# Multi-layer attention decoder chain with feed-forward blocks and a gated scan

A Trainium2 kernel in Tile, and a series of changes to it. Each change is traced through the code, then its result is given.

The kernel keeps 16 batches of 100 tokens in four SBUF tiles `xs[g]` and passes them through self-attention, cross-attention to a context, feed-forward blocks and a recurrent scan. Most matmul operands are split into a high and a low F32R part; TensorE writes the products to PSUM banks tagged `sc`, `mm`, `o` and `h` and the transposes to those tagged `tp`; ScalarE and VectorE evacuate them, and ScalarE, VectorE and GpSimd share the splitting. A `Flow` queue of Python generators interleaves the preparation of later batches and groups with the current one, one step per `tick`, and so fixes the order in which instructions are traced. `later` delays transposes and value products by a number of steps, and value tiles rotate through `turn`. The scheduler derives waits from that traced order and from the release of tile slots.

## The inputs

The reference program's inputs, by name, type and shape:

~~~text
x: float32 [16, 100, 256]
ctx_1024: float32 [16, 361, 256]
L0_xattn_sa_q_W: float32 [256, 256]
L0_xattn_sa_q_b: float32 [256]
L0_xattn_sa_k_W: float32 [256, 256]
L0_xattn_sa_k_b: float32 [256]
L0_xattn_sa_v_W: float32 [256, 256]
L0_xattn_sa_v_b: float32 [256]
L0_xattn_ca_q_W: float32 [256, 256]
L0_xattn_ca_q_b: float32 [256]
L0_xattn_ca_k_W: float32 [256, 256]
L0_xattn_ca_k_b: float32 [256]
L0_xattn_ca_v_W: float32 [256, 256]
L0_xattn_ca_v_b: float32 [256]
L0_xattn_m_Wq: float32 [16, 16, 256]
L0_xattn_m_bq: float32 [16, 16]
L0_xattn_m_Wk: float32 [16, 16, 256]
L0_xattn_m_bk: float32 [16, 16]
L0_xattn_m_Wv: float32 [16, 16, 256]
L0_xattn_m_bv: float32 [16, 16]
L0_xattn_m_Wo: float32 [256, 256]
L0_xattn_m_bo: float32 [256]
L0_xattn_c_Wq: float32 [16, 16, 256]
L0_xattn_c_bq: float32 [16, 16]
L0_xattn_c_Wk: float32 [16, 16, 256]
L0_xattn_c_bk: float32 [16, 16]
L0_xattn_c_Wv: float32 [16, 16, 256]
L0_xattn_c_bv: float32 [16, 16]
L0_xattn_c_Wo: float32 [256, 256]
L0_xattn_c_bo: float32 [256]
L0_xattn_ff_W1: float32 [1024, 256]
L0_xattn_ff_b1: float32 [1024]
L0_xattn_ff_W2: float32 [256, 1024]
L0_xattn_ff_b2: float32 [256]
L0_xattn_ln1_g: float32 [256]
L0_xattn_ln1_b: float32 [256]
L0_xattn_ln2_g: float32 [256]
L0_xattn_ln2_b: float32 [256]
L0_xattn_ln3_g: float32 [256]
L0_xattn_ln3_b: float32 [256]
L1_xattn_sa_wq: float32 [256, 256]
L1_xattn_sa_wk: float32 [256, 256]
L1_xattn_sa_wv: float32 [256, 256]
L1_xattn_sa_wo: float32 [256, 256]
L1_xattn_samlp_wg: float32 [256, 1024]
L1_xattn_samlp_wu: float32 [256, 1024]
L1_xattn_samlp_wd: float32 [1024, 256]
L1_xattn_ca_wq: float32 [256, 256]
L1_xattn_ca_wk: float32 [256, 256]
L1_xattn_ca_wv: float32 [256, 256]
L1_xattn_ca_wo: float32 [256, 256]
L1_xattn_camlp_wg: float32 [256, 1024]
L1_xattn_camlp_wu: float32 [256, 1024]
L1_xattn_camlp_wd: float32 [1024, 256]
L2_xattn_norm1_scale: float32 [256]
L2_xattn_norm2_scale: float32 [256]
L2_xattn_Wq: float32 [256, 256]
L2_xattn_bq: float32 [256]
L2_xattn_Wk: float32 [256, 256]
L2_xattn_bk: float32 [256]
L2_xattn_Wv: float32 [256, 256]
L2_xattn_bv: float32 [256]
L2_xattn_Wz: float32 [256, 256]
L2_xattn_bz: float32 [256]
L2_xattn_Wgz: float32 [256, 256]
L2_xattn_bgz: float32 [256]
L2_xattn_Wgh: float32 [256, 256]
L2_xattn_bgh: float32 [256]
L2_xattn_Wg1: float32 [256, 64]
L2_xattn_bg1: float32 [64]
L2_xattn_Wg2: float32 [64, 256]
L2_xattn_bg2: float32 [256]
L2_xattn_Wgc1: float32 [256, 64]
L2_xattn_bgc1: float32 [64]
L2_xattn_Wgc2: float32 [64, 256]
L2_xattn_bgc2: float32 [256]
L2_xattn_Awq: float32 [256, 256]
L2_xattn_abq: float32 [256]
L2_xattn_Awk: float32 [256, 256]
L2_xattn_abk: float32 [256]
L2_xattn_Awv: float32 [256, 256]
L2_xattn_abv: float32 [256]
L2_xattn_Awo: float32 [256, 256]
L2_xattn_abo: float32 [256]
L2_xattn_Wf1: float32 [256, 1024]
L2_xattn_bf1: float32 [1024]
L2_xattn_Wf2: float32 [1024, 256]
L2_xattn_bf2: float32 [256]
L3_xattn_trans_W: float32 [512, 256]
L3_xattn_trans_b: float32 [256]
~~~

## The kernel

This version passes the check below. Parts that the changes do not touch are left out, as marked.

~~~python
import math
from contextlib import ExitStack
import concourse.bass as bass
import concourse.tile as tile
from concourse import mybir
from concourse.masks import make_identity
from concourse._compat import with_exitstack
F32 = mybir.dt.float32
F32R = mybir.dt.float32r
BF16 = mybir.dt.bfloat16
AF = mybir.ActivationFunctionType
ALU = mybir.AluOpType
AX = mybir.AxisListType
PSUM = bass.MemoryType.PSUM
DRAM = bass.MemoryType.DRAM
P = 128
NB, S, T, D = 16, 100, 361, 256
TC, NTC = 121, 3
TP = TC * NTC
TE = T + 1
TX = 364
FF = 1024
NG, GB = 4, 4
GT = GB * S
HT = GT // 2
NEG = -1.0e30
VECS = [
# ... lines 28 to 34 left out
VCOL, NVEC = {}, 0
# ... lines 36 to 39 left out
def tile_chain(ctx: ExitStack, tc: tile.TileContext, a: dict, out: bass.AP):
    nc = tc.nc
    const = ctx.enter_context(tc.tile_pool(name="const", bufs=1))
    small = ctx.enter_context(tc.tile_pool(name="small", bufs=4))
    dram = ctx.enter_context(tc.tile_pool(name="dram", bufs=2, space=DRAM))
    stage = ctx.enter_context(tc.tile_pool(name="stage", bufs=3))
    pairs = ctx.enter_context(tc.tile_pool(name="pairs", bufs=4))
    tmp = ctx.enter_context(tc.tile_pool(name="tmp", bufs=3))
    att = ctx.enter_context(tc.tile_pool(name="att", bufs=2))
    with tc.tile_pool(name="warm", bufs=1, space=PSUM) as wps, tc.tile_pool(name="warm_s", bufs=1) as wsb:
        one = wsb.tile([P, 512], BF16, name="one")
        nc.vector.memset(one, 1.0)
        junk = wps.tile([P, 512], F32, name="junk")
        for _ in range(20):
            nc.tensor.matmul(junk, lhsT=one[:, :P], rhs=one, start=True, stop=True)
    vec = const.tile([P, NVEC], F32, name="vec")
    nc.sync.dma_start(vec, a["vecs"])
    def vcol(name, c, rows=P):
        k = VCOL[name] + c
        return vec[:rows, k : k + 1]
    def vspan(name, n, rows=P):
        k = VCOL[name]
        return vec[:rows, k : k + n]
    xT = a["xT"].rearrange("(c p) t -> p c t", p=P)
    xs = []
    for g in range(NG):
        xs.append(const.tile([P, 2, GT], F32, name=f"x{g}"))
    def load_x(g):
        nc.sync.dma_start(xs[g], xT[:, :, g * GT : (g + 1) * GT])
    ident = const.tile([P, P], F32, name="ident")
    make_identity(nc, ident)
    identr = const.tile([S, S], F32R, name="identr")
    nc.gpsimd.tensor_copy(identr, ident[:S, :S])
    ones = const.tile([P, P], F32, name="ones")
    nc.gpsimd.memset(ones, 1.0 / D)
    eps5 = const.tile([P, 1], F32, name="eps5")
    nc.gpsimd.memset(eps5, 1e-5)
    eps6 = const.tile([P, 1], F32, name="eps6")
    nc.gpsimd.memset(eps6, 1e-6)
    zero = tmp.tile([S, 4, S], F32, tag="t3", name="zero")
    nc.gpsimd.memset(zero, 0.0)
    mask = const.tile([S, 4, S], F32R, name="mask")
    nc.gpsimd.affine_select(
        out=zero, in_=zero, compare_op=ALU.is_ge, fill=NEG, base=0, pattern=[[0, 4], [-1, S]], channel_multiplier=1
    )
    nc.gpsimd.tensor_copy(mask, zero)
    pexp = [const.tile([S, 4 * S], F32, name=f"P{i}") for i in range(6)]
    vals = []
    for i in range(2):
        t = const.tile([TC, NTC, 512], F32, name=f"va{i}")
        nc.gpsimd.memset(t, 0.0)
        vals.append(t)
    vals4 = [t[:, :, i * D : (i + 1) * D] for t in vals for i in range(2)]
    turns = {}
    def turn(key, of):
        turns[key] = turns.get(key, -1) + 1
        return of[turns[key] % len(of)]
    def wide(v):
        return bass.AP(tensor=v.tensor, offset=v.offset, ap=[list(v.ap[0]), [64, 8], [48, 2], [1, 16]])
    class Flow:
        def __init__(self):
            self.q, self.got, self.each = [], {}, None
        def put(self, key, gen):
            self.q.append((key, gen))
        def front(self, key, gen):
            self.q.insert(0, (key, gen))
        def step(self):
            key, gen = self.q[0]
            try:
                next(gen)
            except StopIteration as r:
                self.q.pop(0)
                self.got[key] = r.value
        def tick(self):
            if self.each:
                self.each()
            if self.q:
                self.step()
        def need(self, key):
            while key not in self.got:
                self.step()
            return self.got.pop(key)
        def drain(self):
            while self.q:
                self.step()
    flow = Flow()
    NPT = 7
    def clear_pads():
        for t in pexp:
            nc.gpsimd.memset(t[:, T:TP], 0.0)
    def mm(dst, ps):
        n = len(ps)
        for i, (l, r) in enumerate(ps):
            nc.tensor.matmul(dst, lhsT=l, rhs=r, start=i == 0, stop=i == n - 1)
    def mm3(dst, ps, first=True, last=True):
        ms = []
        for (lh, ll), (rh, rl) in ps:
            ms += [(lh, rh), (lh, rl), (ll, rh)]
        n = len(ms)
        for i, (l, r) in enumerate(ms):
            nc.tensor.matmul(dst, lhsT=l, rhs=r, start=first and i == 0, stop=last and i == n - 1)
    def part(t, *i):
        return t[:, 0][(slice(None),) + i], t[:, 1][(slice(None),) + i]
    def split(hi, lo, src, fast=False):
        nc.vector.tensor_copy(hi, src)
        if fast:
            nc.vector.tensor_tensor(lo, src, hi, ALU.subtract)
        else:
            nc.gpsimd.tensor_tensor(lo, src, hi, ALU.subtract)
    def split_ps(hi, lo, src, bias=None, scale=None):
        if bias is not None:
            nc.scalar.activation(hi, src, AF.Identity, bias=bias)
            nc.vector.scalar_tensor_tensor(lo, src, bias, hi, ALU.add, ALU.subtract)
        else:
            s = 1.0 if scale is None else scale
            nc.scalar.activation(hi, src, AF.Copy, scale=s)
            nc.vector.scalar_tensor_tensor(lo, src, s, hi, ALU.mult, ALU.subtract)
    def pair(tag="xp", pool=None, name="xp"):
        return (pool or pairs).tile([P, 2, 2, GT], F32R, tag=tag, name=name)
    def split_x(x, fast=True):
        t = pair()
        for c in range(2):
            split(t[:, 0, c, :], t[:, 1, c, :], x[:, c, :], fast or c == 0)
        return t
    def gcols(t):
        return lambda k: part(t, k, slice(None))
    flip = [0]
    def unit_tile(wp):
        return wp.tile([P, 2, 2, D], F32R, tag="w", name="w")
    def load_raw(view):
        raw = stage.tile([P, 2, D], F32, tag="raw", name="raw")
        nc.sync.dma_start(raw, view.rearrange("(c p) n -> p c n", p=P))
        return raw
    def unit(wp, view, scale=None, t=None):
        raw = load_raw(view)
        t = unit_tile(wp) if t is None else t
        flip[0] ^= 1
        s = 1.0 if scale is None else scale
        if flip[0]:
            nc.scalar.activation(t[:, 0], raw, AF.Copy, scale=s)
        elif scale is None:
            nc.vector.tensor_copy(t[:, 0], raw)
        else:
            nc.vector.tensor_scalar(t[:, 0], raw, s, None, ALU.mult)
        if scale is None:
            nc.gpsimd.tensor_tensor(t[:, 1], raw, t[:, 0], ALU.subtract)
        else:
            nc.vector.scalar_tensor_tensor(t[:, 1], raw, s, t[:, 0], ALU.mult, ALU.subtract)
        return t
    def units_up(wp, name):
        return [unit(wp, a[name][:, j * D : (j + 1) * D]) for j in range(FF // D)]
    def units_down(wp, name, scale=None):
        return [unit(wp, a[name][j * D : (j + 1) * D, :], scale) for j in range(FF // D)]
    def wcols(w, k, c):
        return part(w, k, slice(c * P, (c + 1) * P))
    def fuse(ps, t, left, right, n=D, at=0, scale=None):
        for ci in range(2):
            b = ps.tile([P, 512], F32, tag="mm", name="fuse_ps")
            mm(b[:, :n], [(left[:, k, ci * P : (ci + 1) * P], right[:, k, :n]) for k in range(2)])
            split_ps(t[:, 0, ci, at : at + n], t[:, 1, ci, at : at + n], b[:, :n], scale=scale)
    def fuse_bias(ps, dst, w, v, add, chunks, rows=P, at=0):
        b = ps.tile([P, 512], F32, tag="mm", name="fuseb_ps")
        for c in range(chunks):
            mm(b[at : at + rows, c : c + 1], [(w[:, k, c * P : c * P + rows], v(k)) for k in range(2)])
        nc.vector.tensor_tensor(dst[at : at + rows, :chunks], b[at : at + rows, :chunks], add, ALU.add)
    def linear(ps, w, x, to, tag="mm"):
        for c in range(2):
            b = ps.tile([P, 512], F32, tag=tag, name="lin_ps")
            mm3(b[:, :GT], [(wcols(w, k, c), x(k)) for k in range(2)])
            to(c, b[:, :GT])
            yield
    def out_residual(ps, w, o, x, bias):
        def to(c, b):
            if bias is None:
                nc.vector.tensor_tensor(x[:, c, :], b, x[:, c, :], ALU.add)
            else:
                nc.vector.scalar_tensor_tensor(x[:, c, :], b, bias(c), x[:, c, :], ALU.add, ALU.add)
        yield from linear(ps, w, gcols(o), to)
    def run(gen):
        for _ in gen:
            pass
    def rstd_of(ps, src, eps):
        sq = tmp.tile([P, 2, GT], F32, tag="t3", name="sq")
        nc.scalar.activation(sq, src, AF.Square)
        nc.vector.tensor_tensor(sq[:, 0, :], sq[:, 0, :], sq[:, 1, :], ALU.add)
        yield
        v = ps.tile([P, 512], F32, tag="mm", name="var_ps")
        mm(v[:, :GT], [(ones, sq[:, 0, :])])
        r = tmp.tile([P, GT], F32, tag="t1", name="rstd")
        nc.scalar.activation(r, v[:, :GT], AF.Ln, bias=eps)
        nc.scalar.activation(r, r, AF.Exp, scale=-0.5)
        yield
        return r
    def layernorm(ps, x, gname, bname):
        s = tmp.tile([P, GT], F32, tag="t1", name="lnsum")
        nc.vector.tensor_tensor(s, x[:, 0, :], x[:, 1, :], ALU.add)
        yield
        m = ps.tile([P, 512], F32, tag="mm", name="mean_ps")
        mm(m[:, :GT], [(ones, s)])
        xc = tmp.tile([P, 2, GT], F32, tag="t3", name="xc")
        for c in range(2):
            nc.vector.tensor_tensor(xc[:, c, :], x[:, c, :], m[:, :GT], ALU.subtract)
        rstd = yield from rstd_of(ps, xc, eps5)
        for c in range(2):
            nc.vector.scalar_tensor_tensor(xc[:, c, :], xc[:, c, :], vcol(gname, c), rstd, ALU.mult, ALU.mult)
            nc.scalar.activation(x[:, c, :], xc[:, c, :], AF.Identity, bias=vcol(bname, c))
        yield
    def rmsnorm(ps, x, sname):
        rstd = yield from rstd_of(ps, x, eps6)
        n = tmp.tile([P, 2, GT], F32, tag="t3", name="rmsn")
        t = pair()
        for c in range(2):
            nc.vector.scalar_tensor_tensor(n[:, c, :], x[:, c, :], vcol(sname, c), rstd, ALU.mult, ALU.mult)
            split(t[:, 0, c, :], t[:, 1, c, :], n[:, c, :], fast=c == 0)
        yield
        return t
    def load_stack(t, dr, at, n, order, e):
        if e == 16:
            v = dr.rearrange("l (c h e) t -> l h e c t", h=2, e=16)
            for hh in range(2):
                for s, l in enumerate(order):
                    r = 64 * hh + 16 * s
                    nc.sync.dma_start(t[r : r + 16, :, :n].bitcast(F32), v[l, hh][:, :, at : at + n])
        else:
            v = dr.rearrange("l (h e) t -> l e h t", e=32)
            for s, l in enumerate(order):
                nc.sync.dma_start(t[32 * s : 32 * s + 32, :, :n].bitcast(F32), v[l][:, :, at : at + n])
    QO, KO = (0, 1, 0, 1), (0, 0, 1, 1)
    def to_dram(src, n, tag):
        dr = dram.tile([2, D, n], F32, tag=tag, name=tag)
        nc.sync.dma_start(dr.rearrange("l (c p) t -> p l c t", p=P), src[:, :, :, :n].bitcast(F32))
        return dr
    def project(ps, w, x, bias=None, tag="kc"):
        t = pair(tag, att, tag)
        yield from linear(
            ps, w, x, lambda c, b: split_ps(t[:, 0, c, :], t[:, 1, c, :], b, None if bias is None else bias(c))
        )
        return t
    def recips(ps, sums, nh):
        e = D // nh
        rs = small.tile([S, nh, 1], F32, tag="rs", name="rs")
        nc.vector.reciprocal(rs[:, :, 0], sums[:, :nh])
        rx = att.tile([S, nh, e], F32, tag="rx", name="rx")
# ... lines 283 to 286 left out
        tp = ps.tile([P, 512], F32, tag="tp", name="rT_ps")
        for c in range(2):
            nc.tensor.transpose(tp[:, c * S : (c + 1) * S], rf[:, c * P : (c + 1) * P], ident[:S, :S])
        rT = att.tile([P, 2 * S], F32, tag="rT", name="rT")
        nc.scalar.copy(rT, tp[:, : 2 * S])
        return rT
    def normalise(o, rT, oP, bl):
        of = att.tile([P, 2, S], F32, tag="of", name="of")
        nc.vector.tensor_tensor(
            of, o[:, : 2 * S].rearrange("p (c s) -> p c s", c=2), rT.rearrange("p (c s) -> p c s", c=2), ALU.mult
        )
        sl = slice(bl * S, (bl + 1) * S)
        split(oP[:, 0, :, sl], oP[:, 1, :, sl], of)
    def head_units(nh):
        if nh == 16:
            return [[8 * c + i + 2 * j for j in range(4)] for c in range(2) for i in range(2)]
        return [list(range(4 * u, 4 * u + 4)) for u in range(nh // 4)]
    def place(h, nh):
        if nh == 16:
            c, i, j = h // 8, h % 2, (h % 8) // 2
            return c, slice(32 * j, 32 * j + 32), slice(32 * h, 32 * h + 32), i == 0, i == 1
        e = D // nh
        c, j = h * e // P, (h * e) % P
        return c, slice(j, j + e), slice(h * e, (h + 1) * e), True, True
    def values(o, hs, nh, va, rows, pT, n):
        if nh == 4 and len(hs) == 4:
            for u in range(2):
                values(o, hs[2 * u : 2 * u + 2], nh, va, rows, lambda k, i: pT(k, 2 * u + i), n)
            return
        for k in range(n):
            for i, h in enumerate(hs):
                c, r, cols, new, end = place(h, nh)
                nc.tensor.matmul(
                    o[r, c * S : (c + 1) * S], lhsT=va[:rows, k, cols], rhs=pT(k, i),
                    start=new and k == 0, stop=end and k == n - 1,
                )
    def evac(dst, src, act):
        if act:
            nc.scalar.copy(dst, src)
        else:
            nc.vector.tensor_copy(dst, src)
    def cross_phase(ps, nh, pro, load_kv, score, epi, act_of, after=None):
# ... lines 329 to 335 left out
        def later(n, f):
            todo.setdefault(now[0] + n, []).append(f)
        def transposes(b, u, i, pt):
            tp = ps.tile([P, 512], F32, tag="tp", name="pT_ps")
            for c in range(NTC):
                nc.tensor.transpose(tp[:TC, c * S : (c + 1) * S], pt[:, c * TC : (c + 1) * TC], ident[:S, :S])
            pT = att.tile([P, 4 * S], F32, tag="pT", name="pT", bufs=NPT)
            evac(pT[:TC, : NTC * S], tp[:TC, : NTC * S], turn("ev", act_of))
            state[b, u][i] = pT
            if i == 3:
                later(2, lambda: weigh(b, u))
        def weigh(b, u):
            if u == 0:
                outs[b] = ps.tile([P, 512], F32, tag="o", name="o_ps")
            pTs = state.pop((b, u))
            values(outs[b], units[u], nh, kv[b][1], TC, lambda k, i: pTs[i][:TC, k * S : (k + 1) * S], NTC)
            if u == nh // 4 - 1:
                g, bl = b // GB, b % GB
                normalise(outs.pop(b), rT.pop(b), q[g, "o"], bl)
                kv.pop(b)
                if bl == GB - 1:
                    flow.put(("e", g), epi(g, q[g, "o"]))
        def reciprocals(b, sums):
            def run():
                rT[b] = yield from recips(ps, sums, nh)
            gen = run()
            def step():
                if next(gen, gen) is not gen:
                    later(1, step)
            step()
        todo, now = {}, [0]
        lag = 3
        for n in range(len(seq) + 16):
            now[0] = n
            if n < len(seq):
                b, u, i = seq[n]
                g, bl = b // GB, b % GB
                if u == 0 and i == 0:
                    if bl == 0:
# ... lines 375 to 378 left out
                        elif after is not None:
                            flow.put(*after)
                    kv[b] = flow.need(("kv", b))
                    sums = small.tile([S, 16], F32, tag="sums", name="sums")
                if (u, i) == ((2, 2) if nh == 16 else (0, 0)) and b + 1 < NB:
                    flow.front(("kv", b + 1), load_kv(b + 1))
                if i == 0:
                    state[b, u] = {}
                h = units[u][i]
                sc = ps.tile([P, 512], F32, tag="sc", name="sc")
                score(q[g], bl, kv[b][0], h, sc)
                nm = small.tile([S, 1], F32, tag="nm1", name="nm1", bufs=6)
                nc.vector.tensor_reduce(nm, sc[:S, :T], AX.X, ALU.max, negate=True)
                pt = turn("P", pexp)
                nc.scalar.activation(pt[:, :T], sc[:S, :T], AF.Exp, bias=nm, accum_out=sums[:, h : h + 1])
                later(lag, lambda b=b, u=u, i=i, pt=pt: transposes(b, u, i, pt))
                if u == nh // 4 - 1 and i == 3:
                    later(1, lambda b=b, sums=sums: reciprocals(b, sums))
            for f in todo.pop(n, []):
                f()
            flow.tick()
    cparts = []
    def split_context():
        for b in range(NB):
            raw = tmp.tile([P, 2, TX], F32, tag="t3", name="craw")
            nc.sync.dma_start(
                raw, a["ctxT"].rearrange("(c p) t -> p c t", p=P)[:, :, b * TX : (b + 1) * TX]
            )
            cx = att.tile([P, 2, 2, TX], F32R, tag="cx", name="cx")
            nc.vector.tensor_copy(cx[:, 0], raw)
            nc.gpsimd.tensor_tensor(cx[:, 1], raw, cx[:, 0], ALU.subtract)
            cparts.append(to_dram(cx, TX, f"cx{b}"))
            yield
    def load_context(b):
        cx = att.tile([P, 2, 2, TX], F32R, tag="cx", name="cx")
        nc.sync.dma_start(
            cx.bitcast(F32), cparts[b].rearrange("l (c p) t -> p l c t", p=P)
        )
        return cx
    def context_k(ps, cx, wk, bias):
        t = pair("kc", att, "kc")
        for c in range(2):
            q = ps.tile([P, 512], F32, tag="mm", name="k_ps")
            mm3(q[:, :TE], [(wcols(wk, k, c), part(cx, k, slice(0, TE))) for k in range(2)])
            split_ps(t[:, 0, c, :TE], t[:, 1, c, :TE], q[:, :TE], None if bias is None else bias(c))
        return t
    def context_v(ps, cx, wv, nh):
        va = turn("va", vals) if nh == 16 else turn("va4", vals4)
        for c in range(NTC):
            q = ps.tile([P, 512], F32, tag=("sc", "mm", "mm")[c], name="v_ps")
            sl = slice(c * TC, (c + 1) * TC)
            mm3(q[:TC, :D], [(part(cx, k, sl), part(wv, k, slice(0, D))) for k in range(2)])
            if nh == 16:
                evac(wide(va[:, c, :]), q[:TC, :D].rearrange("p (a i e) -> p a i e", i=2, e=16), c != 0)
            else:
                evac(va[:, c, :D], q[:TC, :D], c != 0)
        return va
    def stacked_q(qdr, e):
        qs = []
        for h in range(2):
            t = att.tile([P, 8, HT], F32R, tag="sq", name="sq")
            load_stack(t, qdr, h * HT, HT, QO, e)
            qs.append(t)
        return qs
    def stacked_kv(ps, b, wk, wv, kbias, nh):
        e = D // nh
        cx = load_context(b)
        yield
        k = context_k(ps, cx, wk, kbias)
        kdr = to_dram(k, TE, "kdr")
        ks = att.tile([P, 8, TE], F32R, tag="ks", name="ks")
        load_stack(ks, kdr, 0, TE, KO, e)
        va = context_v(ps, cx, wv, nh)
        return ks, va
    def stacked_score(e):
        def score(qs, bl, ks, h, sc):
            j, r = (h // 2, slice(64 * (h % 2), 64 * (h % 2) + 64)) if e == 16 else (h, slice(0, P))
            at = (bl % 2) * S
            nc.tensor.matmul(
                sc[:S, :TE], lhsT=qs[bl // 2][r, j, at : at + S], rhs=ks[r, j, :TE], start=True, stop=True
            )
        return score
    def wide_kv(ps, b, wk, wv):
        cx = load_context(b)
        yield
        k = context_k(ps, cx, wk, None)
        va = context_v(ps, cx, wv, 4)
        return k, va
    def wide_score(q, bl, k, h, sc):
        r, c = slice(64 * (h % 2), 64 * (h % 2) + 64), h // 2
        sl = slice(bl * S, (bl + 1) * S)
        mm3(sc[:S, :TE], [((q[r, 0, c, sl], q[r, 1, c, sl]), (k[r, 0, c, :TE], k[r, 1, c, :TE]))])
    def self_phase(ps, nh, pro, w, score, epi, causal, beside=None):
# ... lines 472 to 476 left out
        def later(n, f):
            todo.setdefault(now[0] + n, []).append(f)
        def transposes(b, u, pt):
            hs = units[u]
            n = len(hs)
            tp = ps.tile([P, 512], F32, tag="tp", name="pT_ps")
            for i in range(n):
                nc.tensor.transpose(tp[:S, i * S : (i + 1) * S], pt[:, i * S : (i + 1) * S], ident[:S, :S])
            pT = att.tile([P, 4 * S], F32, tag="pT", name="pT", bufs=NPT)
            evac(pT[:S, : n * S], tp[:S, : n * S], turn("ev", (0, 0, 1)))
            for i, h in enumerate(hs):
                piece[b, h] = pT[:S, i * S : (i + 1) * S]
            if nh == 16 or u == nu - 1:
                later(1, lambda: weigh(b, u))
        def weigh(b, u):
            if b not in outs:
                outs[b] = ps.tile([P, 512], F32, tag="o", name="o_ps")
            hs = units[u] if nh == 16 else list(range(4))
            values(outs[b], hs, nh, va[b], S, lambda k_, i: piece.pop((b, hs[i])), 1)
            if u == nu - 1:
                g, bl = b // GB, b % GB
                normalise(outs.pop(b), rT.pop(b), q[g, "o"], bl)
                va.pop(b)
                if bl == GB - 1:
                    flow.put(("e", g), epi(g, q[g, "o"]))
        def reciprocals(b, sums):
            gen = recips(ps, sums, nh)
            next(gen)
            def end():
                try:
                    while True:
                        next(gen)
                except StopIteration as r:
                    rT[b] = r.value
            later(1, end)
        def self_v(b, X):
            bl = b % GB
            sl = slice(bl * S, (bl + 1) * S)
            v = va[b] = turn("va", vals)
            p = ps.tile([P, 512], F32, tag="mm", name="v_ps")
            mm3(p[:S, :D], [(part(X, k, sl), part(w["v"], k, slice(0, D))) for k in range(2)])
            if nh == 16:
                evac(wide(v[:S, 0, :]), p[:S, :D].rearrange("p (a i e) -> p a i e", i=2, e=16), True)
            else:
                evac(v[:S, 0, :D], p[:S, :D], True)
        if not causal:
            flow.put(("q", 0), pro(0))
        for n in range(len(seq) + 6):
            now[0] = n
            if n < len(seq):
# ... lines 527 to 530 left out
                if u == 0:
# ... lines 532 to 539 left out
                    sums = small.tile([S, 16], F32, tag="sums", name="sums")
                sc = ps.tile([P, 512], F32, tag="sc", name="sc")
# ... lines 542 to 547 left out
                nm = small.tile([S, 4], F32, tag="nm", name="nm")
# ... lines 549 to 572 left out
    def hidden_split(hp, kk, h):
        split(hp[:, 0, kk, :], hp[:, 1, kk, :], h, fast=kk == 0)
    def ff_phase(ps, pro, up, w2, b2, after=None, tail=None):
        nj = FF // D
        flow.put(("x", 0), pro(0))
        for g in range(NG):
            X = flow.need(("x", g))
            x = xs[g]
            if g + 1 < NG:
                flow.put(("x", g + 1), pro(g + 1))
            elif after is not None:
                flow.put(*after)
            acc = [ps.tile([P, 512], F32, tag="mm", name="down_ps") for _ in range(2)]
            def down(j, hp):
                for c in range(2):
                    mm3(
                        acc[c][:, :GT], [(wcols(w2[j], kk, c), part(hp, kk, slice(None))) for kk in range(2)],
                        first=j == 0, last=j == nj - 1,
                    )
            before = None
            for j in range(nj):
                hp = pair(name="hp")
                for kk in range(2):
                    h = tmp.tile([P, GT], F32, tag="t1", name="hid")
                    up(X, j, kk, h)
                    hidden_split(hp, kk, h)
                    flow.tick()
                if before is not None:
                    down(*before)
                before = (j, hp)
            if g == NG - 1 and tail is not None:
                flow.put(*tail)
                flow.tick()
            down(*before)
            for c in range(2):
                if b2 is None:
                    nc.vector.tensor_tensor(x[:, c, :], acc[c][:, :GT], x[:, c, :], ALU.add)
                else:
                    nc.vector.scalar_tensor_tensor(
                        x[:, c, :], acc[c][:, :GT], vcol(b2, c), x[:, c, :], ALU.add, ALU.add
                    )
    def gelu_up(ps, func, w1, b1):
        def up(X, j, kk, h):
            b = ps.tile([P, 512], F32, tag="sc", name="up_ps")
            mm3(b[:, :GT], [(wcols(w1[j], k, kk), part(X, k, slice(None))) for k in range(2)])
            nc.scalar.activation(h, b[:, :GT], func, bias=vcol(b1, 2 * j + kk))
        return up
    def swiglu_up(ps, wg, wu):
        def up(X, j, kk, h):
            bs = []
            for w in (wg, wu):
                b = ps.tile([P, 512], F32, tag="sc", name="up_ps")
                mm3(b[:, :GT], [(wcols(w[j], k, kk), part(X, k, slice(None))) for k in range(2)])
                bs.append(b)
            nc.scalar.activation(h, bs[0][:, :GT], AF.Silu)
            nc.vector.tensor_tensor(h, h, bs[1][:, :GT], ALU.mult)
        return up
    def psum_main(stack, tags):
        class Ps:
            def __init__(self):
                self.p = {t: stack.enter_context(tc.tile_pool(name=f"ps_{t}", bufs=n, space=PSUM)) for t, n in tags}
            def tile(self, shape, dt, tag, name):
                return self.p[tag].tile(shape, dt, tag=tag, name=name)
        return Ps()
    MAIN = (("sc", 3), ("tp", 2), ("mm", 2), ("o", 1))
    with ExitStack() as st:
        wp = st.enter_context(tc.tile_pool(name="wa", bufs=12))
        ps = psum_main(st, MAIN)
        bias0 = const.tile([P, 16], F32, name="bias0")
        def attention0(pre, m, at, w, bs):
            for i, x in enumerate("qkv"):
                raw = load_raw(a[f"L0_{pre}_{x}_W"])
                nxt = load_raw(a[f"L0_{m}_W{x}T"])
                if pre == "sa" and i == 0:
                    load_x(0)
                w[x] = unit_tile(wp)
                fuse(ps, w[x], raw, nxt, scale=1.0 / 16.0 if x == "q" else None)
                t = bias0[:, at + 2 * i : at + 2 * i + 2]
                fuse_bias(ps, t, nxt, lambda k: vcol(f"{pre}_{x}_b", k), vspan(f"{m}_b{x}", 2), 2)
                if x == "q":
                    nc.vector.tensor_scalar(t, t, 1.0 / 16.0, None, ALU.mult)
                bs[x] = lambda c, t=t: t[:, c : c + 1]
                yield
            raw = load_raw(a[f"L0_{m}_WoT"])
            w["o"] = unit_tile(wp)
            nc.scalar.activation(w["o"][:, 0], raw, AF.Copy)
            nc.gpsimd.tensor_tensor(w["o"][:, 1], raw, w["o"][:, 0], ALU.subtract)
            t = bias0[:, at + 6 : at + 8]
            fuse_bias(ps, t, raw, lambda k: bs["v"](k), vspan(f"{m}_bo", 2), 2)
            bs["o"] = lambda c: t[:, c : c + 1]
            yield
        w, bs, wc, bc = {}, {}, {}, {}
        first = attention0("sa", "m", 0, w, bs)
        next(first)
        next(first)
        load_x(1)
        def split_gen(g):
            X = split_x(xs[g])
            yield
            return X
        def pro_s0(g):
            X = split_x(xs[g])
# ... lines 675 to 679 left out
            qs = stacked_q(qdr, 16)
            ks = []
            for h in range(2):
                t = att.tile([P, 8, TE], F32R, tag="ks", name="ks")
                load_stack(t, kdr, h * HT, HT, KO, 16)
                ks.append(t)
            return X, qs, ks
        def score0(q, bl, h, dst, end):
            r, j = slice(64 * (h % 2), 64 * (h % 2) + 64), h // 2
            sl = slice((bl % 2) * S, (bl % 2) * S + S)
            nc.tensor.matmul(dst, lhsT=q[1][bl // 2][r, j, sl], rhs=q[2][bl // 2][r, j, sl], start=False, stop=end)
        def epi_s0(g, oP):
            yield from out_residual(ps, w["o"], oP, xs[g], bs["o"])
            yield from layernorm(ps, xs[g], "ln1_g", "ln1_b")
        def pro_c0(g):
            X = split_x(xs[g])
            yield
            q = yield from project(ps, wc["q"], gcols(X), bc["q"])
            return stacked_q(to_dram(q, GT, "qdr"), 16)
        def epi_c0(g, oP):
            yield from out_residual(ps, wc["o"], oP, xs[g], bc["o"])
            yield from layernorm(ps, xs[g], "ln2_g", "ln2_b")
        def beside():
            load_x(2)
            load_x(3)
            yield from attention0("ca", "c", 8, wc, bc)
            yield from split_context()
        flow.put(("q", 0), pro_s0(0))
        flow.step()
        flow.step()
        next(first)
        flow.step()
        next(first)
        self_phase(ps, 16, pro_s0, w, score0, epi_s0, True, beside=beside())
        w1, w2 = units_up(wp, "L0_ff_W1T"), units_down(wp, "L0_ff_W2T")
        cross_phase(
            ps, 16, pro_c0, lambda b: stacked_kv(ps, b, wc["k"], wc["v"], bc["k"], 16), stacked_score(16), epi_c0,
            (0, 1),
        )
        wq = unit(wp, a["L1_sa_wq"], 0.125)
        wk, wv, wo = (unit(wp, a[f"L1_sa_w{x}"]) for x in "kvo")
        ff_phase(ps, split_gen, gelu_up(ps, AF.Gelu, w1, "ff_b1"), w2, "ff_b2")
        def pro_s1(g):
            yield from layernorm(ps, xs[g], "ln3_g", "ln3_b")
            X = split_x(xs[g])
            yield
            q = yield from project(ps, wq, gcols(X), tag="sq")
            k = yield from project(ps, wk, gcols(X), tag="kc")
            return X, q, k
        def score1(Xqk, bl, h, dst, end):
            _, q, k = Xqk
            r, c = slice(64 * (h % 2), 64 * (h % 2) + 64), h // 2
            sl = slice(bl * S, (bl + 1) * S)
            mm3(dst, [((q[r, 0, c, sl], q[r, 1, c, sl]), (k[r, 0, c, sl], k[r, 1, c, sl]))])
        wg, wu = units_up(wp, "L1_samlp_wg"), units_up(wp, "L1_samlp_wu")
        self_phase(ps, 4, pro_s1, {"v": wv}, score1, lambda g, oP: out_residual(ps, wo, oP, xs[g], None), False)
        wd = units_down(wp, "L1_samlp_wd")
        ff_phase(ps, split_gen, swiglu_up(ps, wg, wu), wd, None)
        wq1 = unit(wp, a["L1_ca_wq"], 0.125)
        wk1, wv1, wo1 = (unit(wp, a[f"L1_ca_w{x}"]) for x in "kvo")
        def pro_c1(g):
            X = split_x(xs[g])
            yield
            return (yield from project(ps, wq1, gcols(X), tag="sq"))
        wg1, wu1 = units_up(wp, "L1_camlp_wg"), units_up(wp, "L1_camlp_wu")
        cross_phase(
            ps, 4, pro_c1, lambda b: wide_kv(ps, b, wk1, wv1), wide_score,
            lambda g, oP: out_residual(ps, wo1, oP, xs[g], None), (0, 1),
        )
        wd1 = units_down(wp, "L1_camlp_wd")
        ff_phase(ps, split_gen, swiglu_up(ps, wg1, wu1), wd1, None)
        flow.drain()
    with ExitStack() as st2:
        l2 = st2.enter_context(tc.tile_pool(name="l2", bufs=1))
        wp = st2.enter_context(tc.tile_pool(name="wb", bufs=2))
        sw = l2.tile([P, 8], F32, name="sw")
        bqh, bg1, bo2, bgz, bz = sw[:, 0:2], sw[:, 2:3], sw[:, 3:5], sw[:, 5:7], l2.tile([P, 2], F32, name="bz")
        zt = l2.tile([P, 2, NB, S], F32, name="zt")
        gt = l2.tile([P, 2, NB, S], F32, name="gt")
        ht = l2.tile([P, 2, NB, S], F32, name="ht")
        def grp(t, c, g):
            return t[:, c, g * GB : (g + 1) * GB, :].rearrange("p b s -> p (b s)")
        qdrs = []
        with ExitStack() as st:
            ps = psum_main(st, (("mm", 4), ("sc", 4)))
            space = [att.tile([P, 8, TE], F32R, tag="ks", name="l2w").rearrange("p h t -> p (h t)") for _ in range(2)]
            def cut(i, at, n):
                return space[i][:, at : at + 4 * n].rearrange("p (l k n) -> p l k n", l=2, k=2)
            wqh, wz, wgz, wv1 = cut(0, 0, D), cut(0, 4 * D, D), cut(1, 0, D), cut(1, 4 * D, D)
            wg1 = cut(0, 8 * D, P)
            raw, nxt = load_raw(a["L2_WqT"]), load_raw(a["L2_Awq"])
# ... lines 771 to 773 left out
            sm = l2.tile([P, 2, 2, 64], F32, name="sm")
# ... lines 775 to 781 left out
            g2raw = stage.tile([P, 2, D], F32, tag="raw", name="g2raw")[:, 0, :]
# ... lines 783 to 785 left out
            split(wg2[:, 0, :], wg2[:, 1, :], g2raw)
            nc.vector.tensor_scalar(bz, vspan("bz", 2), 0.5, None, ALU.mult)
            nc.vector.tensor_tensor(bgz, vspan("bgz", 2), vspan("bgh", 2), ALU.add)
            unit(wp, a["L2_Wz"], 0.5, wz)
            unit(wp, a["L2_Wgz"], 2.0, wgz)
            unit(wp, a["L2_Wv"], 0.1, wv1)
            awo_raw = load_raw(a["L2_Awo"])
            fuse_bias(ps, bo2, awo_raw, lambda k: vcol("abv", k), vspan("abo", 2), 2)
            nc.vector.scalar_tensor_tensor(bo2, vspan("bv", 2), 0.1, bo2, ALU.mult, ALU.add)
            half2 = l2.tile([P, 4], F32, name="half2")
            nc.vector.tensor_scalar(half2[:, 0:2], vspan("bg2", 2), 0.5, None, ALU.mult)
            nc.vector.tensor_scalar(half2[:, 2:4], vspan("bgc2", 2), 0.5, None, ALU.mult)
            for g in range(NG):
                flow.put(("n", g), rmsnorm(ps, xs[g], "norm1_scale"))
                X = flow.need(("n", g))
                xg = gcols(X)
                b = ps.tile([P, 512], F32, tag="mm", name="g1_ps")
                mm3(b[:, :GT], [(part(wg1, k, slice(None)), xg(k)) for k in range(2)])
                h = tmp.tile([P, GT], F32, tag="t1", name="gh")
                nc.scalar.activation(h, b[:, :GT], AF.Gelu_apprx_tanh, bias=bg1)
                hp = pair(name="gp")[:, :, 0, :]
                split(hp[:, 0, :], hp[:, 1, :], h)
                zp = pair(name="zp")
                def to_z(c, b):
                    bias = bz[:, c : c + 1]
                    nc.scalar.activation(grp(zt, c, g), b, AF.Identity, bias=bias)
                    split(zp[:, 0, c, :], zp[:, 1, c, :], grp(zt, c, g))
                run(linear(ps, wz, xg, to_z))
                run(linear(
                    ps, wgz, gcols(zp),
                    lambda c, b: nc.scalar.activation(grp(ht, c, g), b, AF.Identity, bias=bgz[:, c : c + 1]),
                ))
                run(out_residual(ps, wv1, X, xs[g], lambda c: bo2[:, c : c + 1]))
                flow.put("qp", project(ps, wqh, xg, lambda c: bqh[:, c : c + 1]))
                qp = flow.need("qp")
                dr = dram.tile([2, D, GT], F32, tag=f"q2_{g}", name=f"q2_{g}")
                nc.sync.dma_start(dr.rearrange("l (c p) t -> p l c t", p=P), qp.bitcast(F32))
                qdrs.append(dr)
                for c in range(2):
                    ts = []
                    for i in range(2):
                        r = slice(64 * i, 64 * i + 64)
                        b = ps.tile([P, 512], F32, tag="sc", name="g2_ps")
                        cs = slice(c * P, (c + 1) * P)
                        mm3(b[:, :GT], [((wg2[r, 0, cs], wg2[r, 1, cs]), (hp[r, 0, :], hp[r, 1, :]))])
                        t = tmp.tile([P, GT], F32, tag="t1", name="th")
# ... lines 832 to 839 left out
        with ExitStack() as st:
            ps = psum_main(st, (("sc", 2), ("tp", 2), ("mm", 1), ("o", 1), ("h", 2)))
            wgh = load_raw(a["L2_Wgh"])
            def scan():
                for t in range(S):
                    th = small.tile([P, 2, NB], F32, tag="th", name="th")
# ... lines 846 to 852 left out
                    b = ps.tile([P, 512], F32, tag="h", name="h_ps")
# ... lines 854 to 862 left out
                    da = small.tile([P, 2, NB], F32, tag="da", name="da")
                    nc.vector.scalar_tensor_tensor(da, h, -0.5, zt[:, :, :, t], ALU.mult, ALU.add)
                    db = small.tile([P, 2, NB], F32, tag="db", name="db")
# ... lines 866 to 871 left out
            def pro_c2(g):
                yield
                return stacked_q(qdrs[g], 32)
# ... lines 875 to 886 left out
    with ExitStack() as st:
        wp = st.enter_context(tc.tile_pool(name="wc", bufs=11))
# ... lines 889 to 895 left out
        for g in range(NG):
            X = split_x(xs[g])
            ti = pair(name="ti")
            for bl in range(GB):
# ... lines 900 to 902 left out
                ct = att.tile([TC, NTC, D], F32, tag="sq", name="ct")
                nc.sync.dma_start(ct, a["ctxp"][b].rearrange("(c p) d -> p c d", p=TC))
                sc = ps.tile([P, 512], F32, tag="sc", name="sc")
                mm3(sc[:S, :TE], [(part(X, k, sl), part(cx, k, slice(0, TE))) for k in range(2)])
                nm = small.tile([S, 4], F32, tag="nm", name="nm")
# ... lines 908 to 912 left out
                tp = ps.tile([P, 512], F32, tag="tp", name="pT_ps")
                for c in range(NTC):
                    nc.tensor.transpose(tp[:TC, c * S : (c + 1) * S], pt[:, c * TC : (c + 1) * TC], ident[:S, :S])
                pT = att.tile([P, 4 * S], F32, tag="pT", name="pT", bufs=NPT)
                evac(pT[:TC, : NTC * S], tp[:TC, : NTC * S], True)
                o = ps.tile([P, 512], F32, tag="o", name="ti_ps")
# ... lines 919 to 924 left out
            y = tmp.tile([P, 2, GT], F32, tag="t3", name="y")
            for c in range(2):
                b = ps.tile([P, 512], F32, tag="mm", name="y_ps")
# ... lines 928 to 937 left out
    def f(name):
        return np.asarray(i[name])
    def col(v, n):
        v = v.reshape(-1)
        p = np.zeros((n * P,), np.float32)
        p[: v.size] = v
        return p.reshape(n, P).T
    def vec(name):
        for pre in ("L0_xattn_", "L2_xattn_", "L3_xattn_"):
            if pre + name in i:
                v = f(pre + name)
                if name == "bgc1":
                    return np.concatenate([np.zeros((64,), np.float32), v])
                return v
        raise KeyError(name)
# ... lines 953 to 977 left out
def kernel(**inputs):
# ... lines 979 to 984 left out
    for name, v in _lay_out(inputs).items():
        arrays[f"in_{name}"] = v
        aps[name] = nc.dram_tensor(f"in_{name}", v.shape, mybir.dt.from_np(v.dtype), kind="ExternalInput").ap()
    out = nc.dram_tensor("out_0", (D, NB * S), F32, kind="ExternalOutput").ap()
# ... lines 989 to 993 left out
~~~

## The check

Each version is built for the chip and then run in the instruction-level simulator with its race detector on. The run must end, and the outputs must be finite and agree with the reference within bounds. A version can fail by a data race (a PSUM bank conflict among them), a semaphore race, a deadlock, NaN or inf, wrong values, a read of memory that it has not written, or a refusal by the build. The simulator fills memory that was never written with NaN and refuses most reads of bytes that still belong to an earlier tile. Tile gives a tile its slot at its first write; tiles of one tag take their slots in the order in which the code first writes them, while other ready work may be reordered; a deadlock over slots is found when the kernel is built.

## Change 1, to the kernel above

~~~diff
--- before.py
+++ after.py
@@ -665,7 +665,6 @@
         first = attention0("sa", "m", 0, w, bs)
         next(first)
         next(first)
-        load_x(1)
         def split_gen(g):
             X = split_x(xs[g])
             yield
~~~

The change deletes the call `load_x(1)` that stood between the second `next(first)` and the definition of `split_gen`. Two things are to be checked: whether `xs[1]` is filled by some other call before `split_x(xs[1])` and the residual adds read it, and whether the remaining calls `load_x(0)`, `load_x(2)` and `load_x(3)` still come before the first read of their groups.

`xs.append(const.tile([P, 2, GT], F32, name=f"x{g}"))` only reserves bytes. A group is brought in by `nc.sync.dma_start(xs[g], xT[:, :, g * GT : (g + 1) * GT])` in `load_x`, and the calls that remain pass 0, 2 and 3. The other printed writers of `xs[g]` are `out_residual`, `layernorm` and the end of `ff_phase`. Each of them takes `x[:, c, :]` as an input before it stores the new value.

So the first access to group 1 is a read. `pro_s0(1)` opens with `X = split_x(xs[g])`, and `split_gen(1)` in `ff_phase` does the same; there `nc.vector.tensor_copy(hi, src)` reads 400 columns that nothing has written.

`load_x(0)` stands in `attention0` under `if pre == "sa" and i == 0:`, which the first `next(first)` reaches before `flow.put(("q", 0), pro_s0(0))`. `load_x(2)` and `load_x(3)` are the first statements of `beside`, ahead of its first yield, and the diff moves none of the three. Group 1 alone is lost: its input never arrives, on a chip as well.

Verdict: it reads memory that it has not written, or goes out of bounds.

Result: the version read memory that it had not written, or went out of bounds.

~~~text
RuntimeError: Attempt to read data for sbuf tensor x1_109 (id: 9) accessed memory that's uninitialized
~~~

## Change 2, to the kernel above

~~~diff
--- before.py
+++ after.py
@@ -123,6 +123,8 @@
             while self.q:
                 self.step()
     flow = Flow()
+    table = ["ln"]
+    nc.scalar.preload_act_table_set("natural_log_exp_and_others")
     NPT = 7
     def clear_pads():
         for t in pexp:
@@ -220,19 +222,26 @@
             pass
     def rstd_of(ps, src, eps):
         sq = tmp.tile([P, 2, GT], F32, tag="t3", name="sq")
-        nc.scalar.activation(sq, src, AF.Square)
-        nc.vector.tensor_tensor(sq[:, 0, :], sq[:, 0, :], sq[:, 1, :], ALU.add)
+        for c in range(2):
+            nc.gpsimd.tensor_tensor(sq[:, c, :], src[:, c, :], src[:, c, :], ALU.mult)
+        nc.gpsimd.tensor_tensor(sq[:, 0, :], sq[:, 0, :], sq[:, 1, :], ALU.add)
+        yield
+        yield
         yield
         v = ps.tile([P, 512], F32, tag="mm", name="var_ps")
         mm(v[:, :GT], [(ones, sq[:, 0, :])])
         r = tmp.tile([P, GT], F32, tag="t1", name="rstd")
+        if table[0] != "ln":
+            nc.scalar.preload_act_table_set("natural_log_exp_and_others")
+            table[0] = "ln"
         nc.scalar.activation(r, v[:, :GT], AF.Ln, bias=eps)
         nc.scalar.activation(r, r, AF.Exp, scale=-0.5)
         yield
         return r
     def layernorm(ps, x, gname, bname):
         s = tmp.tile([P, GT], F32, tag="t1", name="lnsum")
-        nc.vector.tensor_tensor(s, x[:, 0, :], x[:, 1, :], ALU.add)
+        nc.gpsimd.tensor_tensor(s, x[:, 0, :], x[:, 1, :], ALU.add)
+        yield
         yield
         m = ps.tile([P, 512], F32, tag="mm", name="mean_ps")
         mm(m[:, :GT], [(ones, s)])
@@ -242,8 +251,8 @@
         rstd = yield from rstd_of(ps, xc, eps5)
         for c in range(2):
             nc.vector.scalar_tensor_tensor(xc[:, c, :], xc[:, c, :], vcol(gname, c), rstd, ALU.mult, ALU.mult)
-            nc.scalar.activation(x[:, c, :], xc[:, c, :], AF.Identity, bias=vcol(bname, c))
-        yield
+            nc.gpsimd.tensor_scalar(x[:, c, :], xc[:, c, :], vcol(bname, c), None, ALU.add)
+            yield
     def rmsnorm(ps, x, sname):
         rstd = yield from rstd_of(ps, x, eps6)
         n = tmp.tile([P, 2, GT], F32, tag="t3", name="rmsn")
@@ -616,6 +625,7 @@
             b = ps.tile([P, 512], F32, tag="sc", name="up_ps")
             mm3(b[:, :GT], [(wcols(w1[j], k, kk), part(X, k, slice(None))) for k in range(2)])
             nc.scalar.activation(h, b[:, :GT], func, bias=vcol(b1, 2 * j + kk))
+            table[0] = "gelu"
         return up
     def swiglu_up(ps, wg, wu):
         def up(X, j, kk, h):
@@ -625,6 +635,7 @@
                 mm3(b[:, :GT], [(wcols(w[j], k, kk), part(X, k, slice(None))) for k in range(2)])
                 bs.append(b)
             nc.scalar.activation(h, bs[0][:, :GT], AF.Silu)
+            table[0] = "silu"
             nc.vector.tensor_tensor(h, h, bs[1][:, :GT], ALU.mult)
         return up
     def psum_main(stack, tags):
~~~

The change moves squares, sums and the bias add of the norms to GpSimd, adds yields, and preloads the activation table according to `table`. Two things are to be checked: whether `Ln` and `Exp` in `rstd_of` have their table active wherever `table[0]` says "ln", and whether the `t1` and `t3` tiles held across the added yields still get and free their slots without a cycle.

`gelu_up` and `swiglu_up` set `table[0]`, and `rstd_of` then preloads `natural_log_exp_and_others`, a set with both functions. The `Gelu_apprx_tanh` that writes `gh` in layer 2 sets nothing, so the next `rmsnorm` finds "ln" after a Gelu. The Trainium skill's page "ScalarE: Activation LUTs" states that a back-end pass puts a load before every activation that needs one. The flag therefore decides time, and both functions meet their table.

Tags `t1` and `t3` have three slots each. A norm holds `xc` across the yields of `rstd_of` and `sq` until `mm(v[:, :GT], [(ones, sq[:, 0, :])])`: two of `t3`. `craw` takes the third, and both its readers stand before the yield of `split_context`. `lnsum` has its last read before `rstd` is written: one of `t1`; `hid` is read before `flow.tick()`. No slot waits on a later tile of its tag.

The yield between the halves of `x` is safe too: of the queue only `q[0]` is stepped, `beside` reads no `xs`, and `front` inserts only `("kv", ...)` generators, which read no `xs`.

Verdict: it passes the check.

Result: the version passed the check.

## Change 3, to the kernel above

~~~diff
--- before.py
+++ after.py
@@ -423,7 +423,7 @@
             split_ps(t[:, 0, c, :TE], t[:, 1, c, :TE], q[:, :TE], None if bias is None else bias(c))
         return t
     def context_v(ps, cx, wv, nh):
-        va = turn("va", vals) if nh == 16 else turn("va4", vals4)
+        va = turn("va", vals)
         for c in range(NTC):
             q = ps.tile([P, 512], F32, tag=("sc", "mm", "mm")[c], name="v_ps")
             sl = slice(c * TC, (c + 1) * TC)
~~~

The change makes `context_v` take its buffer from the two tiles of `vals` in the four-head and eight-head phases too, instead of the four halves in `vals4`. Two things are to be checked: whether `weigh` for `b - 1` has issued its last read of `va` before `context_v` for `b + 1` writes it, and whether the columns that `values` reads are those written for that batch.

`head_units(4)` gives one unit, so a batch takes four steps and batch b begins at step 4b. There `kv[b]` is taken and `flow.front(("kv", b + 1), load_kv(b + 1))` puts that generator at the head. The tick of step 4b runs `wide_kv` to its `yield`; the tick of step 4b+1 runs `context_k` and `context_v`. The last score of b-1 stands at step 4b-1, `lag = 3` puts its transposes at 4b+2, and `later(2, lambda: weigh(b, u))` puts its `weigh` at 4b+4.

`turn("va", vals)` alternates between two tiles, so b+1 receives the tile of b-1. Its `evac` writes are traced three steps before the matmuls with `lhsT=va[:rows, k, cols]` of b-1. The scheduler keeps that order, so nothing races, yet the weights of b-1 meet the values of b+1.

The columns do agree: `evac` fills `va[:, c, :D]`, 0 to 255, and `place` returns 64 columns per head inside them. Batches 0 to 13 therefore get finite attention outputs computed from the wrong batch.

Verdict: it gives wrong values.

Result: the version gave wrong values.

~~~text
output 0 (16, 100, 256): relative error 8.609e-02 (under 2e-2 is asked for); farthest at (8, 58, 4): -0.10179910063743591 for -0.7663210034370422
~~~

## Change 4, on top of change 2

~~~diff
--- before.py
+++ after.py
@@ -442,10 +442,15 @@
             else:
                 evac(va[:, c, :D], q[:TC, :D], c != 0)
         return va
+    def stack_tile(tag, n):
+        if extra and turn(tag, (0, 0, 1)):
+            return extra[0].tile([P, 8, HT], F32R, tag=tag + "3", name=tag + "3")
+        return att.tile([P, 8, n], F32R, tag=tag, name=tag)
+    extra = []
     def stacked_q(qdr, e):
         qs = []
         for h in range(2):
-            t = att.tile([P, 8, HT], F32R, tag="sq", name="sq")
+            t = stack_tile("sq", HT)
             load_stack(t, qdr, h * HT, HT, QO, e)
             qs.append(t)
         return qs
@@ -647,8 +652,10 @@
         return Ps()
     MAIN = (("sc", 3), ("tp", 2), ("mm", 2), ("o", 1))
     with ExitStack() as st:
-        wp = st.enter_context(tc.tile_pool(name="wa", bufs=12))
         ps = psum_main(st, MAIN)
+        wp = st.enter_context(tc.tile_pool(name="wa", bufs=8))
+        st_extra = ExitStack()
+        extra.append(st_extra.enter_context(tc.tile_pool(name="extra", bufs=1)))
         bias0 = const.tile([P, 16], F32, name="bias0")
         def attention0(pre, m, at, w, bs):
             for i, x in enumerate("qkv"):
@@ -691,7 +698,7 @@
             qs = stacked_q(qdr, 16)
             ks = []
             for h in range(2):
-                t = att.tile([P, 8, TE], F32R, tag="ks", name="ks")
+                t = stack_tile("ks", TE)
                 load_stack(t, kdr, h * HT, HT, KO, 16)
                 ks.append(t)
             return X, qs, ks
@@ -722,13 +729,23 @@
         flow.step()
         next(first)
         self_phase(ps, 16, pro_s0, w, score0, epi_s0, True, beside=beside())
-        w1, w2 = units_up(wp, "L0_ff_W1T"), units_down(wp, "L0_ff_W2T")
+        w1 = units_up(wp, "L0_ff_W1T")
         cross_phase(
             ps, 16, pro_c0, lambda b: stacked_kv(ps, b, wc["k"], wc["v"], bc["k"], 16), stacked_score(16), epi_c0,
             (0, 1),
         )
-        wq = unit(wp, a["L1_sa_wq"], 0.125)
-        wk, wv, wo = (unit(wp, a[f"L1_sa_w{x}"]) for x in "kvo")
+        extra.clear()
+        st_extra.close()
+        wx = st.enter_context(tc.tile_pool(name="wx", bufs=4))
+        w2 = units_down(wx, "L0_ff_W2T")
+        wu = units_up(wp, "L1_samlp_wu")
+        def attention1(pre):
+            ts = []
+            for i in range(2):
+                t = att.tile([P, 8, TE], F32R, tag="ks", name="l1w").rearrange("p h t -> p (h t)")
+                ts += [t[:, k * 4 * D : (k + 1) * 4 * D].rearrange("p (l k n) -> p l k n", l=2, k=2) for k in range(2)]
+            return [unit(None, a[f"L1_{pre}_w{x}"], 0.125 if x == "q" else None, t) for x, t in zip("qkvo", ts)]
+        wq, wk, wv, wo = attention1("sa")
         ff_phase(ps, split_gen, gelu_up(ps, AF.Gelu, w1, "ff_b1"), w2, "ff_b2")
         def pro_s1(g):
             yield from layernorm(ps, xs[g], "ln3_g", "ln3_b")
@@ -742,22 +759,21 @@
             r, c = slice(64 * (h % 2), 64 * (h % 2) + 64), h // 2
             sl = slice(bl * S, (bl + 1) * S)
             mm3(dst, [((q[r, 0, c, sl], q[r, 1, c, sl]), (k[r, 0, c, sl], k[r, 1, c, sl]))])
-        wg, wu = units_up(wp, "L1_samlp_wg"), units_up(wp, "L1_samlp_wu")
+        wg = units_up(wp, "L1_samlp_wg")
+        wd = units_down(wx, "L1_samlp_wd")
         self_phase(ps, 4, pro_s1, {"v": wv}, score1, lambda g, oP: out_residual(ps, wo, oP, xs[g], None), False)
-        wd = units_down(wp, "L1_samlp_wd")
+        wq1, wk1, wv1, wo1 = attention1("ca")
         ff_phase(ps, split_gen, swiglu_up(ps, wg, wu), wd, None)
-        wq1 = unit(wp, a["L1_ca_wq"], 0.125)
-        wk1, wv1, wo1 = (unit(wp, a[f"L1_ca_w{x}"]) for x in "kvo")
         def pro_c1(g):
             X = split_x(xs[g])
             yield
             return (yield from project(ps, wq1, gcols(X), tag="sq"))
         wg1, wu1 = units_up(wp, "L1_camlp_wg"), units_up(wp, "L1_camlp_wu")
+        wd1 = units_down(wx, "L1_camlp_wd")
         cross_phase(
             ps, 4, pro_c1, lambda b: wide_kv(ps, b, wk1, wv1), wide_score,
             lambda g, oP: out_residual(ps, wo1, oP, xs[g], None), (0, 1),
         )
-        wd1 = units_down(wp, "L1_camlp_wd")
         ff_phase(ps, split_gen, swiglu_up(ps, wg1, wu1), wd1, None)
         flow.drain()
     with ExitStack() as st2:
@@ -814,6 +830,7 @@
                 mm3(b[:, :GT], [(part(wg1, k, slice(None)), xg(k)) for k in range(2)])
                 h = tmp.tile([P, GT], F32, tag="t1", name="gh")
                 nc.scalar.activation(h, b[:, :GT], AF.Gelu_apprx_tanh, bias=bg1)
+                table[0] = "gelu"
                 hp = pair(name="gp")[:, :, 0, :]
                 split(hp[:, 0, :], hp[:, 1, :], h)
                 zp = pair(name="zp")
~~~

The change shrinks pool `wa`, adds pools `extra` and `wx`, rotates some `sq` and `ks` tiles into `extra`, and keeps layer 1 attention weights in `ks` tiles. Two things are to be checked: whether `wo` stays intact for queued `out_residual` work when `attention1("ca")` claims its slot, and whether the `extra` tiles' last reads precede the writes of `wx` over their bytes.

`wo` lies in the second `l1w` tile of `attention1("sa")`, and those two tiles fill both `ks` slots of `att`. `attention1("ca")` asks for two more. A slot is released only after all accessors of its tile, later traced ones included, so the new units that take the slot of `wo` wait for every `out_residual` that reads `wo`. The last `out_residual` is put at n = 33 of `self_phase` and ends with the tick of n = 35, before `attention1("ca")` is traced; it needs `oP`, `wo` and an `mm` bank, but no new weight. The wait ends with `wo` intact.

`stack_tile` sends every third tile of a tag to one slot in `extra` and the rest to two in `att`, so tile k waits for tile k-3, which belongs to an earlier group. Their readers are `score0` and `stacked_score(16)`, traced before `extra.clear()` and `st_extra.close()`. `wx` opens afterwards, and its writes wait for those reads.

The eight `wa` slots hold 4 + 4 layer 0 weights, then `w1` and `wu`, `wg` and `wu`, `wg1` and `wu1`; `w2`, `wd` and `wd1` follow one another in the four of `wx`.

Verdict: it passes the check.

Result: the version passed the check.

## Change 5, on top of change 2

~~~diff
--- before.py
+++ after.py
@@ -231,17 +231,13 @@
         v = ps.tile([P, 512], F32, tag="mm", name="var_ps")
         mm(v[:, :GT], [(ones, sq[:, 0, :])])
         r = tmp.tile([P, GT], F32, tag="t1", name="rstd")
-        if table[0] != "ln":
-            nc.scalar.preload_act_table_set("natural_log_exp_and_others")
-            table[0] = "ln"
         nc.scalar.activation(r, v[:, :GT], AF.Ln, bias=eps)
         nc.scalar.activation(r, r, AF.Exp, scale=-0.5)
         yield
         return r
     def layernorm(ps, x, gname, bname):
         s = tmp.tile([P, GT], F32, tag="t1", name="lnsum")
-        nc.gpsimd.tensor_tensor(s, x[:, 0, :], x[:, 1, :], ALU.add)
-        yield
+        nc.vector.tensor_tensor(s, x[:, 0, :], x[:, 1, :], ALU.add)
         yield
         m = ps.tile([P, 512], F32, tag="mm", name="mean_ps")
         mm(m[:, :GT], [(ones, s)])
@@ -625,7 +621,6 @@
             b = ps.tile([P, 512], F32, tag="sc", name="up_ps")
             mm3(b[:, :GT], [(wcols(w1[j], k, kk), part(X, k, slice(None))) for k in range(2)])
             nc.scalar.activation(h, b[:, :GT], func, bias=vcol(b1, 2 * j + kk))
-            table[0] = "gelu"
         return up
     def swiglu_up(ps, wg, wu):
         def up(X, j, kk, h):
@@ -635,7 +630,6 @@
                 mm3(b[:, :GT], [(wcols(w[j], k, kk), part(X, k, slice(None))) for k in range(2)])
                 bs.append(b)
             nc.scalar.activation(h, bs[0][:, :GT], AF.Silu)
-            table[0] = "silu"
             nc.vector.tensor_tensor(h, h, bs[1][:, :GT], ALU.mult)
         return up
     def psum_main(stack, tags):
@@ -814,6 +808,7 @@
                 mm3(b[:, :GT], [(part(wg1, k, slice(None)), xg(k)) for k in range(2)])
                 h = tmp.tile([P, GT], F32, tag="t1", name="gh")
                 nc.scalar.activation(h, b[:, :GT], AF.Gelu_apprx_tanh, bias=bg1)
+                table[0] = "gelu"
                 hp = pair(name="gp")[:, :, 0, :]
                 split(hp[:, 0, :], hp[:, 1, :], h)
                 zp = pair(name="zp")
~~~

The change drops the table preload from `rstd_of` and the `table` updates in `gelu_up` and `swiglu_up`, adds one update in layer 2, and returns `lnsum` to VectorE with one yield fewer. Two things are to be checked: whether `Ln` and `Exp` run with their table set loaded after `Gelu` or `Silu`, and whether `layernorm` still orders its tiles and `xs[g]` correctly with fewer steps.

`rstd_of` now issues `AF.Ln` and `AF.Exp` with no preload, although `AF.Gelu` and `AF.Silu` run on the same engine between norms. `table` keeps its definition, and the added `table[0] = "gelu"` is a store that no printed line reads. The Trainium skill's page "ScalarE: Activation LUTs" says a back-end pass places a table load before each activation that needs one. The deleted preload was thus a hint about time, and both functions still find their set.

In `layernorm`, `lnsum` is written by VectorE from two SBUF halves and read by `mm(m[:, :GT], [(ones, s)])` one yield later. A yield only sets traced order; the wait between the engines comes from the tile dependency. `lnsum` is done before `rstd` is written, one of three `t1` slots; `xc` and `sq` take two of three `t3` slots.

`need` and `tick` step `q[0]`, so a norm ends before anything queued behind it starts. Only `("kv", ...)` generators enter in front, and they read no `xs[g]`. Both halves of `x` are therefore written first.

Verdict: it passes the check.

Result: the version passed the check.

## Change 6, to the kernel above

~~~diff
--- before.py
+++ after.py
@@ -89,7 +89,6 @@
         t = const.tile([TC, NTC, 512], F32, name=f"va{i}")
         nc.gpsimd.memset(t, 0.0)
         vals.append(t)
-    vals4 = [t[:, :, i * D : (i + 1) * D] for t in vals for i in range(2)]
     turns = {}
     def turn(key, of):
         turns[key] = turns.get(key, -1) + 1
@@ -379,9 +378,9 @@
                         elif after is not None:
                             flow.put(*after)
                     kv[b] = flow.need(("kv", b))
+                    if b + 1 < NB:
+                        flow.front(("kv", b + 1), load_kv(b + 1))
                     sums = small.tile([S, 16], F32, tag="sums", name="sums")
-                if (u, i) == ((2, 2) if nh == 16 else (0, 0)) and b + 1 < NB:
-                    flow.front(("kv", b + 1), load_kv(b + 1))
                 if i == 0:
                     state[b, u] = {}
                 h = units[u][i]
@@ -423,7 +422,7 @@
             split_ps(t[:, 0, c, :TE], t[:, 1, c, :TE], q[:, :TE], None if bias is None else bias(c))
         return t
     def context_v(ps, cx, wv, nh):
-        va = turn("va", vals) if nh == 16 else turn("va4", vals4)
+        va = turn("va", vals)
         for c in range(NTC):
             q = ps.tile([P, 512], F32, tag=("sc", "mm", "mm")[c], name="v_ps")
             sl = slice(c * TC, (c + 1) * TC)
~~~

The change removes `vals4`, gives every cross phase the two `vals` buffers, and queues `load_kv(b + 1)` as soon as `kv[b]` is taken. Two things are to be checked: whether `weigh` for `b - 1` has issued its last read of `va` before `context_v` for `b + 1` writes that buffer, and whether the `ks`, `kc` and `cx` tiles for `b + 1` can get their slots that early.

Every cross phase now queues `load_kv(b + 1)` at the first step of b, and its one yield spreads it over two ticks. With 16 heads a batch takes 16 steps, so `context_v` for b+1 runs in the tick of step 16b+1. The last score of b-1 is step 16b-1, its transposes follow at 16b+2, and `weigh(b - 1, 3)` at 16b+4. `turn("va", vals)` hands b+1 the tile of b-1, so unit 3, heads 9, 11, 13 and 15, reads the values of b+1.

That phase is traced first. The four-head phase holds a second fault from the loss of `vals4`: `context_v` at 4b+1, `weigh` at 4b+4, and all four heads are hit.

The `att` slots, two for each tag named here, suffice. `ks` of b-1 was last read at step 16b-1 and the four-head `kc` at 4b-1; in these phases `cx` is read only by `context_k` and `context_v` beside it. Nothing blocks or races: the writes precede the reads as traced, and batches 0 to 13 are weighted with another batch's values.

Verdict: it gives wrong values.

Result: the version gave wrong values.

~~~text
output 0 (16, 100, 256): relative error 8.756e-02 (under 2e-2 is asked for); farthest at (8, 58, 4): -0.10079306364059448 for -0.7663210034370422
~~~
